# A change to a kernel

A Trainium2 kernel in raw Bass. Each change is traced through the code before it is run; then its result is given, and at the end why.

## The inputs

The reference program's inputs, by name, type and shape:

~~~text
x: float32 [32, 128, 512]
ctx_512: float32 [32, 128, 128]
g_xattn: float32 [1]
g_ffn: float32 [1]
L0_ffn_Wr: float32 [512, 7]
L0_ffn_br: float32 [7]
L0_ffn_gate_bias: float32 [7]
L0_ffn_Wup: float32 [7, 512, 512]
L0_ffn_bup: float32 [7, 512]
L0_ffn_Wgate: float32 [7, 512, 512]
L0_ffn_bgate: float32 [7, 512]
L0_ffn_Wdown: float32 [7, 512, 512]
L0_ffn_bdown: float32 [7, 512]
L0_ffn_Wsu: float32 [512, 512]
L0_ffn_bsu: float32 [512]
L0_ffn_Wsg: float32 [512, 512]
L0_ffn_bsg: float32 [512]
L0_ffn_Wsd: float32 [512, 512]
L0_ffn_bsd: float32 [512]
~~~

## The kernel

This version passes the check below. Parts that the changes do not touch are left out, as marked.

~~~python
import concourse.bass as bass
from concourse import mybir
from contextlib import ExitStack
import numpy as np
F32 = mybir.dt.float32
F16 = mybir.dt.float16
I32 = mybir.dt.int32
ALU = mybir.AluOpType
ACT = mybir.ActivationFunctionType
AX = mybir.AxisListType
P = 128
NB = 32
HID = 512
KT = HID // P
# ... lines 15 to 21 left out
E_R = 7
E_ALL = 8
TT = 256
# ... lines 25 to 27 left out
SLOT_TILES = NB * P * 2 // TT + E_R - 1
SH_TILES = NB * P // TT
SH_A = SH_TILES // 2
# ... lines 31 to 37 stand in the diff
        return
    eng.wait_ge(sem, value)
def program(nc, a, out):
    ctx = ExitStack()
    phase = ExitStack()
    with ctx:
        def sb(name, shape, dt, where=ctx):
            return where.enter_context(nc.sbuf_tensor(name, shape, dt))
        def sem(name):
            return ctx.enter_context(nc.semaphore(name))
# ... lines 48 to 54 stand in the diff
        tri = sb("tri", [P, P], F16)
        one16 = sb("one16", [P, P], F16)
        gts = sb("gts", [P, 2], F32)
        tg = sb("tg", [P, 2], F32)
        st1 = sb("st1", [P, NB, 6], F32)
        mv1 = sb("mv1", [P, NB, 2], F32)
        ln = sb("ln", [P, 6, NB], F32)
        ln2 = sb("ln2", [P, 6, NB], F32)
        st2 = sb("st2", [P, NB, 6], F32)
        mv2 = sb("mv2", [P, NB, 2], F32)
        eps = sb("eps", [P, 1], F32)
        wr32 = sb("wr32", [P, KT, E_R], F32)
# ... lines 67 to 76 stand in the diff
        xn32 = sa("xn32", [P, 2, HID], F32)
        qcat = sa("qcat", [P, 2, NH, 4, D], F16)
        kcat = sa("kcat", [P, 2, NKV, 2, 4, D], F16)
        qT = sa("qT", [P, 2, BLK, P], F16)
        kT = sa("kT", [P, 2, NKV, P], F16)
        negm = sa("negm", [P, 2, UNITS, HPU], F16)
# ... lines 83 to 96 left out
        msum = sa("msum", [P, NB, 8], F16)
        mx = sa("mx", [P, NB], F32)
        rev8 = sa("rev8", [P, 8], F32)
        sel = sa("sel", [P, 2, NB], F32)
        ex = sa("ex", [P, 2, NB], F32)
        e8 = sa("e8", [P, 6, 8], F32)
# ... lines 103 to 111 stand in the diff
        bd = sb("bd", [P, 2, HID], F32)
        xs = sb("xs", [P, 2, 2, 2 * HID], F16)
        xT = sb("xT", [P, 2, 2, KT, TT], F16)
        u32 = sb("u32", [P, 2, KT, TT], F32)
        uhl = sb("uhl", [P, 2, KT, TT], F16)
        sl = sb("sl", [P, KT, TT], F32)
# ... lines 118 to 126 stand in the diff
                  "xn_ready kh_ready qh_ready k_split v_ready q_split tk_done tq0_done tq1_done kT_ready qT0_ready qT1_ready "
                  "plo_g plo_v m_done max_done t_done exp_done pv_done att_ready x1_ready rec_done st2_ready "
                  "w64_ready whi_ready wlo_ready "
# ... lines 130 to 136 stand in the diff
        w_out = [sem(f"w_out{j}") for j in range(2)]
        x2_out = [sem(f"x2_out{j}") for j in range(2)]
# ... lines 139 to 148 stand in the diff
        Ob = PS[3]
        Rb16 = [Rb[:, j, :].bitcast(F16).rearrange("p (n c) -> p n c", c=P) for j in range(2)]
        Obv = [Ob[:, j, 0:(NH // 2) * (D + 1)].rearrange("p (h c) -> p h c", c=D + 1) for j in range(2)]
        LG = PS[0][:, 0, 0:NB * 8].rearrange("p (b e) -> p b e", e=8)
        def over_batches(eng, body):
            body(0, 0, True, False)
            body(0, 1, False, False)
            body(1, 0, False, False)
            with eng.Fori(1, NB // 2 - 1) as i:
# ... lines 158 to 163 stand in the diff
            n = NB // XC
            for c in range(XC):
                sp.dma_start(X[:, c * n:(c + 1) * n, :], xv[:, c * n:(c + 1) * n, :]).then_inc(x_in[c], 16)
                if c == 0:
                    sp.dma_start(C[:, :, :], a["ctx"].rearrange("b t d -> t b d")).then_inc(S["ctx_in"], 16)
                    sp.dma_start(gts[:, 0:1], a["g_xattn"].unsqueeze(0).to_broadcast([P, 1])).then_inc(S["const_in"], 16)
                    sp.dma_start(gts[:, 1:2], a["g_ffn"].unsqueeze(0).to_broadcast([P, 1])).then_inc(S["const_in"], 16)
                    sp.dma_start(brb[:, :], a["br"].unsqueeze(0).to_broadcast([P, E_R])).then_inc(S["const_in"], 16)
                    sp.dma_start(gbb[:, :], a["gbias"].unsqueeze(0).to_broadcast([P, E_R])).then_inc(S["const_in"], 16)
                    sp.dma_start(wr32[:, :, :], a["wr"].rearrange("(k p) e -> p k e", p=P)).then_inc(S["wr_in"], 16)
            def load_w(b, par):
                sp.dma_start(wst[:, par, :, :], a["wall"][b]).then_inc(w_in[par], 16)
            def store_w(half, par, last):
                b = 2 * half + par
                sp.wait_ge(S["wlo_ready"], b + 1)
# ... lines 179 to 185 left out
            with sp.Fori(0, NB // KT - 1) as e:
                for j in range(KT):
                    sp.wait_ge(S["wlo_ready"], KT * e + j + 1)
# ... lines 189 to 193 left out
            def store_x2(i):
                for par in range(2):
                    b = 2 * i + par
                    sp.wait_ge(S["x2l_ready"], b + 1)
                    sp.wait_ge(S["x2h_ready"], b + 1)
                    sp.dma_start(xnd[bass.ds(b * P, P), :], xhl[:, par, :, :].rearrange("p h c -> p (h c)")).then_inc(x2_out[par], 16)
            with sp.Fori(0, NB // 2) as i:
                store_x2(i)
            sp.wait_ge(S["phaseC"], 1)
            for par in range(2):
# ... lines 204 to 276 stand in the diff
            def link(ins):
                cp[0] += 1
                ins.then_inc(S["chainp"], 1)
                g.wait_ge(S["chainp"], cp[0])
# ... lines 281 to 283 left out
            g.affine_select(out=id32[:, :], in_=id32[:, :], compare_op=ALU.not_equal, fill=1.0, base=0,
                            pattern=[[-1, P]], channel_multiplier=1).then_inc(S["id_ready"], 1)
            g.wait_ge(S["id_ready"], 2)
            g.tensor_copy(id16[:, :], id32[:, :]).then_inc(S["id_ready"], 1)
            g.affine_select(out=tri[:, :], in_=one16[:, :], compare_op=ALU.is_gt, fill=0.0, base=0,
                            pattern=[[1, P]], channel_multiplier=-1).then_inc(S["id_ready"], 1)
# ... lines 290 to 292 left out
            g.wait_ge(S["vone"], 4)
            for par in range(2):
                g.memset(kcat[:, par, :, :, 3, 0:1], 1.0).then_inc(S["vone"], 1)
# ... lines 296 to 304 stand in the diff
            g.dma_start(idd.rearrange("(c p) o -> c (p o)", p=P), idr[:, :]).then_inc(S["idz"], 16)
            def split_kq(half, par):
                b = 2 * half + par
                g.wait_ge(S["kh_ready"], b + 1)
                cv = C[:, bass.ds(b, 1), :].rearrange("p o (h d) -> p (o h) d", d=D)
                g.tensor_tensor(kcat[:, par, :, :, 1, :], cv.unsqueeze(2).to_broadcast([P, NKV, 2, D]),
                                kcat[:, par, :, :, 0, :], ALU.subtract).then_inc(S["k_split"], 1)
                g.wait_ge(S["qh_ready"], b + 1)
                g.wait_ge(S["xn_ready"], b + 1)
                g.tensor_tensor(qcat[:, par, :, 0, :], xn32[:, par, :].rearrange("p (h d) -> p h d", d=D),
                                qcat[:, par, :, 1, :], ALU.subtract).then_inc(S["q_split"], 1)
            def low_p(half, par, u):
                g.wait_ge(S["exp_done"], 2 * (UNITS * (2 * half + par) + u + 1))
                g.tensor_tensor(Ps[:, u % 2, 1, :, :], Pt[:, u % 2, :, :], Ps[:, u % 2, 0, :, :], ALU.subtract).then_inc(S["plo_g"], 1)
            def residual(half, par):
                b = 2 * half + par
                g.wait_ge(S["att_ready"], 2 * b + 2)
                xv = X[:, bass.ds(b, 1), :].rearrange("p o c -> p (o c)")
                g.tensor_tensor(xv, xv, att[:, par, :], ALU.add).then_inc(S["x1_ready"], 1)
            def weights_lo(half, par):
                b = 2 * half + par
                g.wait_ge(S["whi_ready"], b + 1)
                g.tensor_tensor(whl[:, par, :, 1, :], wst[:, par, :, :], whl[:, par, :, 0, :], ALU.subtract).then_inc(S["wlo_ready"], 1)
# ... lines 328 to 340 left out
            def low2(i, first):
                for par in range(2):
# ... lines 343 to 345 left out
                    g.tensor_tensor(xhl[:, par, 1, :], xn32[:, par, :], xhl[:, par, 0, :], ALU.subtract).then_inc(S["x2l_ready"], 1)
            low2(0, True)
            with g.Fori(1, NB // 2) as i:
                low2(i, False)
# ... lines 350 to 408 stand in the diff
            act.activation(tg[:, :], gts[:, :], ACT.Tanh).then_inc(S["tanh_done"], 1)
            act.wait_ge(S["id_ready"], 1)
            act.wait_ge(S["var1"], 1)
# ... lines 412 to 416 left out
            def high(half, par):
# ... lines 418 to 424 left out
                act.activation(qcat[:, par, :, 1:3, :], X[:, bass.ds(b, 1), :].rearrange("p o (h d) -> p (o h) d", d=D).unsqueeze(2).to_broadcast([P, NH, 2, D]),
                               ACT.Identity, bias=ln[:, 1, bass.ds(b, 1)], scale=ln[:, 0, bass.ds(b, 1)]).then_inc(S["qh_ready"], 1)
# ... lines 427 to 461 left out
            def norm2(i, first):
                for par in range(2):
# ... lines 464 to 467 left out
                    act.activation(xhl[:, par, 0, :], X[:, bass.ds(b, 1), :].rearrange("p o c -> p (o c)"),
                                   ACT.Identity, bias=ln2[:, 1, bass.ds(b, 1)], scale=ln2[:, 0, bass.ds(b, 1)]).then_inc(S["x2h_ready"], 1)
# ... lines 470 to 473 left out
            act.activation(ex[:, :, :], sel[:, :, :], ACT.Exp).then_inc(S["rt_exp"], 1)
            act.wait_ge(S["phaseC"], 1)
            def evac_x(i, par):
                act.wait_ge(S["xt_done"], 2 * i + 1)
# ... lines 478 to 488 stand in the diff
                                             bias=bb[:, par, 0, m:m + 1], scale=1.0 / WS)
                    ins.then_inc(S["u_ready"], 2 // 2)
            def gate_out(i, par):
                for hf in range(2):
                    act.wait_ge(S["l2_done"], 2 * i + hf + 1)
                    need(act, S["g_ready"], 2 * i - 1 + hf)
                    for m in range(2 * hf, 2 * hf + 2):
# ... lines 496 to 519 stand in the diff
            def link(ins):
                cv[0] += 1
                ins.then_inc(S["chain"], 1)
                v.wait_ge(S["chain"], cv[0])
            n = NB // XC
            v.wait_ge(S["wr_in"], 16)
            v.tensor_scalar(wr32[:, :, :], wr32[:, :, :], WS, None, ALU.mult).then_inc(S["wrs_ready"], 1)
# ... lines 527 to 547 left out
            v.tensor_tensor(wrs[:, 1, :, :], wr32[:, :, :], wrs[:, 0, :, :], ALU.subtract).then_inc(S["wrs_ready"], 1)
            def norm1(half, par):
                b = 2 * half + par
                need(v, S["q_split"], b - 1)
                v.tensor_scalar(xn32[:, par, :], X[:, bass.ds(b, 1), :].rearrange("p o c -> p (o c)"), ln[:, 0, bass.ds(b, 1)],
                                ln[:, 1, bass.ds(b, 1)], ALU.mult, ALU.add).then_inc(S["xn_ready"], 1)
# ... lines 554 to 561 left out
            def maxes(half, par, u):
                k = 2 * (UNITS * (2 * half + par) + u)
                for odd in range(2):
                    v.wait_ge(S["m_done"], k + odd + 1)
                    v.tensor_reduce(negm[:, par, u, odd * 4:odd * 4 + 4], Mb[:, odd, :].rearrange("p (j t) -> p j t", t=CTX),
                                    AX.X, ALU.max, negate=True).then_inc(S["max_done"], 1)
            def low_p(half, par, u):
                v.wait_ge(S["exp_done"], 2 * (UNITS * (2 * half + par) + u + 1))
                v.tensor_tensor(Ps[:, u % 2, 1, :, :], Pt[:, u % 2, :, :], Ps[:, u % 2, 0, :, :], ALU.subtract).then_inc(S["plo_v"], 1)
            def normalise(half, par, hf):
                b = 2 * half + par
                v.wait_ge(S["pv_done"], UNITS * b + 2 * hf + 2)
                v.reciprocal(rec[:, hf, :], Obv[hf][:, :, D]).then_inc(S["rec_done"], 1)
                v.wait_ge(S["rec_done"], 4 * b + 2 * hf + 1)
                v.tensor_scalar(rec[:, hf, :], rec[:, hf, :], tg[:, 0:1], None, ALU.mult).then_inc(S["rec_done"], 1)
                v.wait_ge(S["rec_done"], 4 * b + 2 * hf + 2)
                need(v, S["x1_ready"], b - 1)
                v.tensor_tensor(att[:, par, hf * 256:(hf + 1) * 256].rearrange("p (h d) -> p h d", d=D), Obv[hf][:, :, 0:D],
                                rec[:, hf, :].unsqueeze(2).to_broadcast([P, NH // 2, D]), ALU.mult).then_inc(S["att_ready"], 1)
# ... lines 581 to 625 left out
            def norm2(i, first):
                for par in range(2):
# ... lines 628 to 630 left out
                    v.tensor_scalar(xn32[:, par, :], X[:, bass.ds(b, 1), :].rearrange("p o c -> p (o c)"), ln2[:, 0, bass.ds(b, 1)],
                                    ln2[:, 1, bass.ds(b, 1)], ALU.mult, ALU.add).then_inc(S["x2n_ready"], 1)
# ... lines 633 to 662 left out
            v.tensor_tensor(msum[:, :, :], oh[:, 0, :, :], oh[:, 1, :, :], ALU.add).then_inc(S["rt_mask"], 1)
            link(v.tensor_tensor(mx[:, :], sel[:, 0, :], sel[:, 1, :], ALU.max))
            v.tensor_tensor(sel[:, :, :], sel[:, :, :], mx[:, :].unsqueeze(1).to_broadcast([P, 2, NB]), ALU.subtract).then_inc(S["rt_sel"], 1)
# ... lines 666 to 689 left out
            link(v.tensor_scalar(e8[:, 5, :], e8[:, 5, :], float(TT), None, ALU.mult))
            tot = dst
            link(v.tensor_tensor(tot[:, :, :], src[:, :, :], r1[:, :, :], ALU.subtract))
            link(v.tensor_tensor(tot[:, :, :], tot[:, :, :], over_b(e8[:, 5, :]), ALU.add))
            link(v.tensor_tensor(tot[:, :, :], tot[:, :, :], RNK, ALU.add))
# ... lines 695 to 712 stand in the diff
                need(v, S["l1_done"], 2 * i - 2)
                v.tensor_copy(xT[:, par, :, :, P:TT], PS[3][:, 1, :].bitcast(F16).rearrange("p (h k c) -> p h k c", h=2, k=KT)).then_inc(S["xTv_ready"], 1)
            def split_u(i, par):
                for hf in range(2):
                    ms = slice(2 * hf, 2 * hf + 2)
                    v.wait_ge(S["u_ready"], 2 * i + hf + 1)
                    need(v, S["l2_done"], 2 * i)
                    v.tensor_copy(uhl[:, 0, ms, :], u32[:, par, ms, :]).then_inc(S["uh_ready"], 1)
                    v.wait_ge(S["uh_ready"], 2 * i + hf + 1)
                    v.tensor_tensor(uhl[:, 1, ms, :], u32[:, par, ms, :], uhl[:, 0, ms, :], ALU.subtract).then_inc(S["ul_ready"], 1)
            def gating(i, par):
# ... lines 724 to 777 stand in the diff
            pe.wait_ge(S["vone"], 6)
            def tr_k(half, par):
                b = 2 * half + par
                pe.wait_ge(S["k_split"], b + 1)
                need(pe, S["qT1_ready"], b)
# ... lines 783 to 890 left out
            with pe.Fori(1, NB // 2) as i:
                gates(i, False)
            pe.wait_ge(S["rt_mask"], 1)
            pe.wait_ge(S["exp_done"], 2 * UNITS * NB)
# ... lines 895 to 905 stand in the diff
                    for n in range(2 * KT):
# ... lines 907 to 914 stand in the diff
                        for n, (w, x, k) in enumerate(TERMS):
# ... lines 916 to 930 stand in the diff
                    for n, (w, x, k) in enumerate(TERMS):
# ... lines 932 to 954 stand in the diff
    from concourse import mybir as _mybir
    from concourse.bass_utils import run_bass_kernel_spmd as _run
    def joined(routed, shared):
        return np.concatenate([np.asarray(routed), np.asarray(shared)[None]], axis=0)
# ... lines 959 to 961 left out
    bcol = cols.reshape(E_ALL, 2 * KT, P).transpose(0, 2, 1)
# ... lines 963 to 976 left out
~~~

## The check

Each version is built for the chip and then run in the instruction-level simulator with its race detector on. The run must end, and the outputs must be finite and agree with the reference within bounds. A version can fail by a data race, a semaphore race, a deadlock, NaN or inf, wrong values, a read of memory that it has not written, or a refusal by the build. The simulator fills memory that was never written with NaN and refuses most reads of bytes that still belong to an earlier tile.

## Change 1, to the kernel above

~~~diff
--- before.py
+++ after.py
@@ -31,7 +31,8 @@
 N_TILES = SLOT_TILES + SH_TILES
 SH_B0 = SH_A + SLOT_TILES
 R_COLS = SLOT_TILES * TT // P
-COLS = N_TILES * TT // P
+EARLY = NB * SH_A // SH_TILES
+SB = 4
 XC = 8
 def need(eng, sem, value):
     if isinstance(value, int) and value <= 0:
@@ -48,7 +49,7 @@
         wsc = nc.dram_tensor("wsc", (E_ALL, 3, P, KT * 2 * HID), F16, kind="Internal").ap()
         xnd = nc.dram_tensor("xnd", (NB * P, 2 * HID), F16, kind="Internal").ap()
         idd = nc.dram_tensor("idd", (R_COLS * P, 1), F32, kind="Internal").ap()
-        ysl = nc.dram_tensor("ysl", (COLS * P, HID), F32, kind="Internal").ap()
+        ysl = nc.dram_tensor("ysl", (SH_B0 * TT, HID), F32, kind="Internal").ap()
         X = sb("X", [P, NB, HID], F32)
         id16 = sb("id16", [P, P], F16)
         id32 = sb("id32", [P, P], F32)
@@ -67,10 +68,16 @@
         wrs = sb("wrs", [P, 2, KT, E_R], F16)
         brb = sb("brb", [P, E_R], F32)
         gbb = sb("gbb", [P, E_R], F32)
-        idx = sb("idx", [P, COLS], I32)
-        pos = sb("pos", [P, 2, NB], I32)
+        idx = sb("idx", [P, R_COLS], I32)
+        pos = sb("pos", [P, NB, 2], I32)
         prb = sb("prb", [P, 2, NB], F32)
         etab = sb("etab", [P, N_TILES], I32)
+        chg = sb("chg", [P, N_TILES], I32)
+        tok = sb("tok", [P, NB], F32)
+        idr = sb("idr", [R_COLS, P], F32)
+        rpos = sb("rpos", [P, NB, 2], I32)
+        sct = sb("sct", [P, 2, SB, 2], I32)
+        stk = sb("stk", [P, 2, SB], F32)
         def sa(name, shape, dt):
             return sb(name, shape, dt, phase)
         C = sa("C", [P, NB, NKV * D], F32)
@@ -103,9 +110,6 @@
         i8 = sa("i8", [P, 2, 8], I32)
         it = sa("it", [P, SLOT_TILES], F32)
         ef = sa("ef", [P, 2, SLOT_TILES], F32)
-        tok = sa("tok", [P, NB], F32)
-        idr = sa("idr", [R_COLS, P], F32)
-        ex_i = sa("ex_i", [P, 2, NB], I32)
         phase.close()
         wb = sb("wb", [P, 2, 3, KT, 2, HID], F16)
         bb = sb("bb", [P, 2, 2, KT], F32)
@@ -118,9 +122,11 @@
         g32 = sb("g32", [P, KT, TT], F32)
         ghl = sb("ghl", [P, 2, KT, TT], F16)
         ixr = sb("ixr", [P, 2, 2], I32)
+        ixf = sb("ixf", [P, 4, 2], I32)
         yb = sb("yb", [P, 2, 2, HID], F32)
-        yg = sb("yg", [P, 2, 3, HID], F32)
-        ob = sb("ob", [P, 2, HID], F32)
+        yg = sb("yg", [P, 4, 2, HID], F32)
+        ys = sb("ys", [P, 2, HID], F32)
+        ob = sb("ob", [P, 4, HID], F32)
         PS = [ctx.enter_context(nc.psum_tensor(f"PS{i}", [P, 2, 512], F32)) for i in range(4)]
         S = {}
         for n in ("ctx_in const_in wr_in id0 id_ready ones_ready vone tanh_done tg_free var1 std1 ln1_ready chain chainp "
@@ -130,7 +136,7 @@
                   "var2 std2 ln2_ready x2n_ready x2h_ready x2l_ready t2_done x2T_ready gate_done wrs_ready wrh_ready "
                   "rt_mask rt_cnt rt_sel rt_exp rt_pos rt_etab idz id_scat id_load idT idx_ready phaseC "
                   "xt_done xTa_ready xTv_ready l1_done l2_done l3_done u_ready uh_ready ul_ready s_ready g_ready gh_ready gl_ready y_ready "
-                  "ix_ready cmb_done").split():
+                  "ix_ready sct_ready cx").split():
             S[n] = sem(n)
         x_in = [sem(f"x_in{c}") for c in range(XC)]
         w_in = [sem(f"w_in{j}") for j in range(2)]
@@ -139,10 +145,13 @@
         wl_in = [[sem(f"wl_in{l}{j}") for j in range(2)] for l in range(3)]
         bi_in = [sem(f"bi_in{j}") for j in range(2)]
         xs_in = [sem(f"xs_in{j}") for j in range(2)]
+        xg_in = [sem(f"xg_in{j}") for j in range(2)]
         y_out = [sem(f"y_out{j}") for j in range(2)]
-        yg_in = [sem(f"yg_in{j}") for j in range(2)]
-        ysh_in = [sem(f"ysh_in{j}") for j in range(2)]
-        o_out = [sem(f"o_out{j}") for j in range(2)]
+        scat = [sem(f"scat{j}") for j in range(2)]
+        yg_in = [sem(f"yg_in{j}") for j in range(4)]
+        ys_in = [sem(f"ys_in{j}") for j in range(2)]
+        cmb = [sem(f"cmb{j}") for j in range(4)]
+        o_out = [sem(f"o_out{j}") for j in range(4)]
         block = ctx.enter_context(nc.Block())
         Mb, Tb = PS[0], PS[1]
         Rb = PS[2]
@@ -158,6 +167,28 @@
                 body(i, 1, False, False)
                 body(i + 1, 0, False, False)
             body(NB // 2 - 1, 1, False, True)
+        def loads(half):
+            if isinstance(half, int):
+                return min(max(1, half - SH_A // 2 + 2), SLOT_TILES // 2 + 2)
+            return half - SH_A // 2 + 2
+        def tokens(half, shared=None):
+            if shared is None:
+                shared = not SH_A // 2 <= half < SH_B0 // 2
+            if not shared:
+                return xg_in, 32 * (half - SH_A // 2 + 1)
+            late = isinstance(half, int) and half < SH_A // 2 or shared == "early"
+            return xs_in, 32 * (half + 1 if late else half - SLOT_TILES // 2 + 1)
+        def over_tiles(tile):
+            first, second = SH_A // 2, SH_B0 // 2
+            peeled = [0], [first - 1], [second - 1, second], [N_TILES // 2 - 1]
+            loops = [(lambda h: 1, lambda h: tokens(h, "early")), (loads, lambda h: tokens(h, False)),
+                     (lambda h: loads(N_TILES), lambda h: tokens(h, "late"))]
+            for n, halves in enumerate(peeled):
+                for half in halves:
+                    for par in range(2):
+                        tile(half, par, loads, tokens)
+                if n < 3:
+                    yield halves[-1] + 1, peeled[n + 1][0], *loops[n]
         @block.sync
         def _(sp):
             xv = a["x"].rearrange("b p d -> p b d")
@@ -204,73 +235,87 @@
                 sp.wait_ge(w_out[par], 16 * (NB // 2))
             def expert(i):
                 return sp.value_load(etab[0:1, bass.ds(i, 1)], min_val=0, max_val=E_ALL - 1)
-            def load_layer(l, e, par):
+            def other(i):
+                return {"cond": sp.value_load(chg[0:1, bass.ds(i, 1)], min_val=0, max_val=1)}
+            def load_layer(l, e, par, cond):
                 sp.dma_start(wb[:, par, l, :, :, :].rearrange("p k h c -> p (k h c)"),
-                             wsc[bass.ds(e, 1), l].rearrange("o p r -> (o p) r")).then_inc(wl_in[l][par], 16)
-            def load_bias(e, par):
+                             wsc[bass.ds(e, 1), l].rearrange("o p r -> (o p) r"), **cond).then_inc(wl_in[l][par], 16)
+            def load_bias(e, par, cond):
                 sp.dma_start(bb[:, par, :, :].rearrange("p l k -> p (l k)"),
-                             a["bcol"][bass.ds(e, 1)].rearrange("o p r -> (o p) r")).then_inc(bi_in[par], 16)
-                sp.dma_start(bd[:, par, :], a["bdown"][bass.ds(e, 1), :].to_broadcast([P, HID])).then_inc(bi_in[par], 16)
+                             a["bcol"][bass.ds(e, 1)].rearrange("o p r -> (o p) r"), **cond).then_inc(bi_in[par], 16)
+                sp.dma_start(bd[:, par, :], a["bdown"][bass.ds(e, 1), :].to_broadcast([P, HID]), **cond).then_inc(bi_in[par], 16)
             def store_y(i, par):
                 sp.wait_ge(S["y_ready"], 2 * i + 2)
                 sp.dma_start(ysl[bass.ds(i * TT, TT), :].rearrange("(t p) c -> p t c", p=P), yb[:, par, :, :]).then_inc(y_out[par], 16)
+            def load_x(i, par, b):
+                need(sp, S["xt_done"], 2 * i - 2)
+                for t in range(2):
+                    sp.dma_start(xs[:, par, t, :], xnd[bass.ds((b + t) * P, P), :]).then_inc(xs_in[par], 16)
+            always = {}
             for i in range(2):
-                e = expert(i)
-                load_bias(e, i)
+                load_x(i, i, 2 * i)
                 for l in range(3):
-                    load_layer(l, e, i)
-            e = expert(2)
-            sp.wait_ge(S["l1_done"], 2)
-            load_layer(0, e, 0)
-            def tile(i, par, more2, more3):
-                if more2:
-                    e2 = expert(i + 2)
-                if more3:
+                    load_layer(l, E_R, i, always)
+                    if l == 0:
+                        load_bias(E_R, i, always)
+            with sp.Fori(0, SH_A // 2 - 1) as h:
+                for par in range(2):
+                    load_x(2 * h + par + 2, par, 4 * h + 2 * par + 4)
+                    store_y(2 * h + par, par)
+            def turn(i, par, cond2, cond3, xb=None):
+                e2 = expert(i + 2)
+                k2 = cond2(i + 2)
+                if cond3 is not None:
                     e3 = expert(i + 3)
-                if more2:
-                    sp.wait_ge(S["l2_done"], 2 * i + 2)
-                    load_layer(1, e2, par)
-                if more3:
+                    k3 = cond3(i + 3)
+                sp.wait_ge(S["l2_done"], 2 * i + 2)
+                load_layer(1, e2, par, k2)
+                if xb is not None:
+                    load_x(i + 2, par, xb)
+                if cond3 is not None:
                     sp.wait_ge(S["l1_done"], 2 * i + 4)
-                    load_layer(0, e3, 1 - par)
-                if more2:
-                    sp.wait_ge(S["l3_done"], 2 * i + 2)
-                    load_layer(2, e2, par)
+                    load_layer(0, e3, 1 - par, k3)
+                sp.wait_ge(S["l3_done"], 2 * i + 2)
+                load_layer(2, e2, par, k2)
                 store_y(i, par)
-                if more2:
-                    load_bias(e2, par)
-            with sp.Fori(0, N_TILES // 2 - 2) as h:
-                tile(2 * h, 0, True, True)
-                tile(2 * h + 1, 1, True, True)
-            for i in range(N_TILES - 4, N_TILES):
-                tile(i, i % 2, i + 2 < N_TILES, i + 3 < N_TILES)
-            for par in range(2):
-                sp.wait_ge(y_out[par], 16 * (N_TILES // 2))
-            def load_sh(b, base, par):
-                sp.dma_start(yg[:, par, 2, :], ysl[bass.ds(base + b * P, P), :]).then_inc(ysh_in[par], 16)
-            def put(b, par):
-                sp.wait_ge(S["cmb_done"], b + 1)
-                sp.dma_start(out[b].rearrange("p c -> p c") if isinstance(b, int) else out[bass.ds(b, 1)].rearrange("o p c -> (o p) c"),
-                             ob[:, par, :]).then_inc(o_out[par], 16)
-            load_sh(0, 0, 0)
-            load_sh(1, 0, 1)
-            half = NB // 2
-            with sp.Fori(0, half // 2 - 1) as h:
-                for par in range(2):
-                    put(2 * h + par, par)
-                    load_sh(2 * h + par + 2, 0, par)
-            off = SH_B0 * TT - half * P
-            for par in range(2):
-                put(half - 2 + par, par)
-                load_sh(half + par, off, par)
-            with sp.Fori(half // 2, half - 1) as h:
-                for par in range(2):
-                    put(2 * h + par, par)
-                    load_sh(2 * h + par + 2, off, par)
-            for par in range(2):
-                put(NB - 2 + par, par)
-            for par in range(2):
-                sp.wait_ge(o_out[par], 16 * (NB // 2))
+                load_bias(e2, par, k2)
+            def yes(i):
+                return always
+            e = expert(SH_A)
+            sp.wait_ge(S["l1_done"], 2 * SH_A - 2)
+            load_layer(0, e, 0, always)
+            turn(SH_A - 2, 0, yes, yes)
+            turn(SH_A - 1, 1, yes, other)
+            with sp.Fori(SH_A // 2, SH_B0 // 2 - 1) as h:
+                for par in range(2):
+                    turn(2 * h + par, par, other, other)
+            turn(SH_B0 - 2, 0, other, other, EARLY)
+            turn(SH_B0 - 1, 1, other, None, EARLY + 2)
+            def early_rows(n):
+                for k in range(2):
+                    need(sp, cmb[k], n)
+                    sp.dma_start(ys[:, k, :], ysl[bass.ds((2 * n + k) * P, P), :]).then_inc(ys_in[k], 16)
+            def puts(n):
+                for slot in range(4):
+                    sp.wait_ge(cmb[slot], n + 1)
+                    b = 2 * n + slot % 2 + (EARLY if slot >= 2 else 0)
+                    sp.dma_start(out[bass.ds(b, 1)].rearrange("o p c -> (o p) c"), ob[:, slot, :]).then_inc(o_out[slot], 16)
+            n_late = SH_TILES - SH_A
+            load_x(SH_B0 + 2, 0, EARLY + 4)
+            early_rows(0)
+            def late(j, par, more):
+                if more:
+                    load_x(SH_B0 + j + 2, par, EARLY + 2 * j + 4)
+                puts(j - 1)
+                early_rows(j)
+            with sp.Fori(0, n_late // 2 - 2) as h:
+                late(2 * h + 1, 1, True)
+                late(2 * h + 2, 0, True)
+            for j in range(n_late - 3, n_late):
+                late(j, j % 2, j + 2 < n_late)
+            puts(n_late - 1)
+            for slot in range(4):
+                sp.wait_ge(o_out[slot], 16 * n_late)
         @block.gpsimd
         def _(g):
             cp = [0]
@@ -296,9 +341,6 @@
             g.iota(tok[:, :], pattern=[[P, NB]], base=0, channel_multiplier=1, allow_small_or_imprecise_dtypes=True).then_inc(S["id_ready"], 1)
             g.iota(rev8[:, :], pattern=[[-1, 8]], base=8, channel_multiplier=0, allow_small_or_imprecise_dtypes=True).then_inc(S["id_ready"], 1)
             g.iota(it[:, :], pattern=[[1, SLOT_TILES]], base=0, channel_multiplier=0, allow_small_or_imprecise_dtypes=True).then_inc(S["id_ready"], 1)
-            ca = SH_A * TT // P
-            g.iota(idx[:, 0:ca], pattern=[[P, ca]], base=0, channel_multiplier=1).then_inc(S["idx_ready"], 1)
-            g.iota(idx[:, COLS - ca:COLS], pattern=[[P, ca]], base=ca * P, channel_multiplier=1).then_inc(S["idx_ready"], 1)
             g.memset(etab[:, 0:SH_A], E_R).then_inc(S["idx_ready"], 1)
             g.memset(etab[:, SH_B0:N_TILES], E_R).then_inc(S["idx_ready"], 1)
             link(g.memset(idr[:, :], 0.0))
@@ -350,59 +392,58 @@
             g.wait_ge(S["idz"], 16)
             g.wait_ge(S["rt_pos"], 1)
             g.wait_ge(S["id_ready"], 7)
-            for b in range(NB):
-                for k in range(2):
-                    g.indirect_dma_start(out=idd, out_offset=bass.IndirectOffsetOnAxis(ap=ex_i[:, k, b:b + 1], axis=0),
-                                         in_=tok[:, b:b + 1], in_offset=None).then_inc(S["id_scat"], 16)
+            def scatter(h, first):
+                for j in range(2):
+                    if not first:
+                        g.wait_ge(scat[j], 16 * 2 * SB * h)
+                        g.nop(nofuse=True)
+                    g.tensor_copy(sct[:, j, :, :], rpos[:, bass.ds((2 * h + j) * SB, SB), :]).then_inc(S["sct_ready"], 1)
+                    g.tensor_copy(stk[:, j, :], tok[:, bass.ds((2 * h + j) * SB, SB)]).then_inc(S["sct_ready"], 1)
+                    g.wait_ge(S["sct_ready"], 4 * h + 2 * j + 2)
+                    g.nop(nofuse=True)
+                    for b in range(SB):
+                        for k in range(2):
+                            g.indirect_dma_start(out=idd, out_offset=bass.IndirectOffsetOnAxis(ap=sct[:, j, b, k:k + 1], axis=0),
+                                                 in_=stk[:, j, b:b + 1], in_offset=None).then_inc(scat[j], 16)
+            scatter(0, True)
+            with g.Fori(1, NB // SB // 2) as h:
+                scatter(h, False)
+            for j in range(2):
+                g.wait_ge(scat[j], 16 * NB)
+            g.dma_start(idr[:, :], idd.rearrange("(c p) o -> c (p o)", p=P)).then_inc(S["id_load"], 16)
             for par in range(2):
                 g.wait_ge(x2_out[par], 16 * (NB // 2))
-            g.wait_ge(S["id_scat"], 16 * 2 * NB)
-            g.dma_start(idr[:, :], idd.rearrange("(c p) o -> c (p o)", p=P)).then_inc(S["id_load"], 16)
-            g.wait_ge(S["idx_ready"], 5)
             g.wait_ge(S["phaseC"], 1)
+            g.wait_ge(S["idx_ready"], 3)
             def gather(i, par):
-                need(g, S["xt_done"], 2 * i - 2)
+                g.wait_ge(S["xt_done"], 2 * i - 2)
                 g.nop(nofuse=True)
-                g.tensor_copy(ixr[:, par, :], idx[:, bass.ds(2 * i, 2)]).then_inc(S["ix_ready"], 1)
-                g.wait_ge(S["ix_ready"], i + 1)
+                g.tensor_copy(ixr[:, par, :], idx[:, bass.ds(2 * (i - SH_A), 2)]).then_inc(S["ix_ready"], 1)
+                g.wait_ge(S["ix_ready"], i - SH_A + 1)
                 g.nop(nofuse=True)
                 for t in range(2):
                     g.indirect_dma_start(out=xs[:, par, t, :], out_offset=None, in_=xnd,
-                                         in_offset=bass.IndirectOffsetOnAxis(ap=ixr[:, par, t:t + 1], axis=0)).then_inc(xs_in[par], 16)
-            def g_lo(i):
-                for hf in range(2):
-                    g.wait_ge(S["gh_ready"], 2 * i + hf + 1)
-                    g.tensor_tensor(ghl[:, 1, 2 * hf:2 * hf + 2, :], g32[:, 2 * hf:2 * hf + 2, :],
-                                    ghl[:, 0, 2 * hf:2 * hf + 2, :], ALU.subtract).then_inc(S["gl_ready"], 1)
-            gather(0, 0)
-            gather(1, 1)
-            g_lo(0)
-            gather(2, 0)
-            with g.Fori(0, N_TILES // 2 - 2) as h:
-                g_lo(2 * h + 1)
-                gather(2 * h + 3, 1)
-                g_lo(2 * h + 2)
-                gather(2 * h + 4, 0)
-            g_lo(N_TILES - 3)
-            gather(N_TILES - 1, 1)
-            g_lo(N_TILES - 2)
-            g_lo(N_TILES - 1)
+                                         in_offset=bass.IndirectOffsetOnAxis(ap=ixr[:, par, t:t + 1], axis=0)).then_inc(xg_in[par], 16)
+            with g.Fori(SH_A // 2, SH_B0 // 2) as h:
+                for par in range(2):
+                    gather(2 * h + par, par)
             for par in range(2):
-                g.wait_ge(y_out[par], 16 * (N_TILES // 2))
-            def fetch(b, par):
-                g.nop(nofuse=True)
-                g.tensor_copy(ixr[:, par, :].unsqueeze(2), pos[:, :, bass.ds(b, 1)]).then_inc(S["ix_ready"], 1)
-                g.wait_ge(S["ix_ready"], N_TILES + b + 1)
-                g.nop(nofuse=True)
-                for k in range(2):
-                    g.indirect_dma_start(out=yg[:, par, k, :], out_offset=None, in_=ysl,
-                                         in_offset=bass.IndirectOffsetOnAxis(ap=ixr[:, par, k:k + 1], axis=0)).then_inc(yg_in[par], 16)
-            fetch(0, 0)
-            fetch(1, 1)
-            with g.Fori(1, NB // 2) as h:
-                for par in range(2):
-                    g.wait_ge(S["cmb_done"], 2 * h + par - 1)
-                    fetch(2 * h + par, par)
+                g.wait_ge(y_out[par], 16 * (SH_B0 // 2))
+            def fetch(n):
+                for slot in range(4):
+                    b = 2 * n + slot % 2 + (EARLY if slot >= 2 else 0)
+                    if not isinstance(n, int):
+                        g.wait_ge(cmb[slot], n)
+                        g.nop(nofuse=True)
+                    g.tensor_copy(ixf[:, slot, :].unsqueeze(1), pos[:, bass.ds(b, 1), :]).then_inc(S["ix_ready"], 1)
+                    g.wait_ge(S["ix_ready"], SLOT_TILES + 4 * n + slot + 1)
+                    g.nop(nofuse=True)
+                    for k in range(2):
+                        g.indirect_dma_start(out=yg[:, slot, k, :], out_offset=None, in_=ysl,
+                                             in_offset=bass.IndirectOffsetOnAxis(ap=ixf[:, slot, k:k + 1], axis=0)).then_inc(yg_in[slot], 16)
+            fetch(0)
+            with g.Fori(1, SH_TILES - SH_A) as n:
+                fetch(n)
         @block.scalar
         def _(act):
             act.wait_ge(S["const_in"], 64)
@@ -478,11 +519,11 @@
                 need(act, S["l1_done"], 2 * i - 2)
                 act.activation(xT[:, par, :, :, 0:P], PS[3][:, 0, :].bitcast(F16).rearrange("p (h k c) -> p h k c", h=2, k=KT),
                                ACT.Copy).then_inc(S["xTa_ready"], 1)
-            def up_out(i, par):
+            def up_out(i, par, n_loads):
                 for hf in range(2):
                     act.wait_ge(S["l1_done"], 2 * i + hf + 1)
                     if hf == 0:
-                        act.wait_ge(bi_in[par], 32 * (i // 2 + 1) if isinstance(i, int) else i_half[0] * 32 + 32)
+                        act.wait_ge(bi_in[par], 32 * n_loads)
                         need(act, S["g_ready"], 2 * i - 2)
                     for m in range(2 * hf, 2 * hf + 2):
                         ins = act.activation(u32[:, par, m, :], PS[0][:, hf, bass.ds((m % 2) * TT, TT)], ACT.Identity,
@@ -496,24 +537,20 @@
                         ins = act.activation(sl[:, m, :], PS[1][:, hf, bass.ds((m % 2) * TT, TT)], ACT.Silu,
                                              bias=bb[:, par, 1, m:m + 1], scale=1.0 / WS)
                     ins.then_inc(S["s_ready"], 1)
-            i_half = [0]
             evac_x(0, 0)
-            up_out(0, 0)
-            def tile(half, par, last):
+            up_out(0, 0, 1)
+            def tile(half, par, loads_of, tokens_of):
                 i = 2 * half + par
+                last = isinstance(i, int) and i == N_TILES - 1
                 if not last:
                     evac_x(i + 1, 1 - par)
                 gate_out(i, par)
                 if not last:
-                    i_half[0] = half + par
-                    up_out(i + 1, 1 - par)
-            tile(0, 0, False)
-            tile(0, 1, False)
-            with act.Fori(1, N_TILES // 2 - 1) as h:
-                tile(h, 0, False)
-                tile(h, 1, False)
-            tile(N_TILES // 2 - 1, 0, False)
-            tile(N_TILES // 2 - 1, 1, True)
+                    up_out(i + 1, 1 - par, loads_of(half + par))
+            for lo, hi, *of in over_tiles(tile):
+                with act.Fori(lo, hi) as h:
+                    tile(h, 0, *of)
+                    tile(h, 1, *of)
         @block.vector
         def _(v):
             cv = [0]
@@ -695,18 +732,17 @@
             for k in range(2):
                 link(v.tensor_tensor(r1[:, :, :], tot[:, :, :], oh[:, k, :, :], ALU.mult))
                 link(v.tensor_reduce(sel[:, k, :], r1[:, :, :], AX.X, ALU.add))
-            v.tensor_copy(ex_i[:, :, :], sel[:, :, :]).then_inc(S["rt_pos"], 1)
+            v.tensor_copy(rpos[:, :, :].rearrange("p b k -> p k b"), sel[:, :, :]).then_inc(S["rt_pos"], 1)
             link(v.tensor_scalar(sel[:, :, :], sel[:, :, :], float(SH_A * TT), None, ALU.add))
-            link(v.tensor_copy(pos[:, :, :], sel[:, :, :]))
+            link(v.tensor_copy(pos[:, :, :].rearrange("p b k -> p k b"), sel[:, :, :]))
             link(v.memset(ef[:, 0, :], 0.0))
             for e in range(E_R):
                 link(v.scalar_tensor_tensor(out=ef[:, (e + 1) % 2, :], in0=it[:, :], scalar=e8[:, ends, e:e + 1],
                                             in1=ef[:, e % 2, :], op0=ALU.is_ge, op1=ALU.add))
             link(v.tensor_scalar(ef[:, 0, :], ef[:, E_R % 2, :], float(E_R - 1), None, ALU.min))
             link(v.tensor_copy(etab[:, SH_A:SH_B0], ef[:, 0, :]))
-            v.wait_ge(S["idT"], 1)
-            v.tensor_copy(idx[:, SH_A * TT // P:COLS - (SH_TILES - SH_A) * TT // P], PS[0][:, 1, 0:R_COLS]).then_inc(S["idx_ready"], 1)
-            v.wait_ge(S["idx_ready"], 5)
+            v.wait_ge(S["idx_ready"], 2)
+            link(v.tensor_tensor(chg[:, 2:N_TILES], etab[:, 2:N_TILES], etab[:, 0:N_TILES - 2], ALU.not_equal))
             v.memset(mx[:, :], 0.0).then_inc(S["phaseC"], 1)
             def evac_x(i, par):
                 v.wait_ge(S["xt_done"], 2 * i + 2)
@@ -724,54 +760,78 @@
                 for hf in range(2):
                     ms = slice(2 * hf, 2 * hf + 2)
                     v.wait_ge(S["s_ready"], 2 * i + hf + 1)
-                    need(v, S["gl_ready"], 2 * i)
                     v.tensor_tensor(g32[:, ms, :], sl[:, ms, :], u32[:, par, ms, :], ALU.mult).then_inc(S["g_ready"], 1)
                     v.wait_ge(S["g_ready"], 2 * i + hf + 1)
                     need(v, S["l3_done"], 2 * i)
                     v.tensor_copy(ghl[:, 0, ms, :], g32[:, ms, :]).then_inc(S["gh_ready"], 1)
-            def down_out(i, par, half):
+                    v.wait_ge(S["gh_ready"], 2 * i + hf + 1)
+                    v.tensor_tensor(ghl[:, 1, ms, :], g32[:, ms, :], ghl[:, 0, ms, :], ALU.subtract).then_inc(S["gl_ready"], 1)
+            def down_out(i, par, stored):
                 for t in range(2):
                     v.wait_ge(S["l3_done"], 2 * i + t + 1)
-                    if t == 0 and not (isinstance(i, int) and i < 2):
-                        v.wait_ge(y_out[par], 16 * half)
+                    if t == 0:
+                        need(v, y_out[par], 16 * stored)
                     v.scalar_tensor_tensor(out=yb[:, par, t, :], in0=PS[2][:, t, :], scalar=1.0 / WS, in1=bd[:, par, :],
                                            op0=ALU.mult, op1=ALU.add).then_inc(S["y_ready"], 1)
+            def step_of(n, k):
+                for slot in range(4):
+                    b = 2 * n + slot % 2 + (EARLY if slot >= 2 else 0)
+                    xv = X[:, bass.ds(b, 1), :].rearrange("p o c -> p (o c)")
+                    if k < 2:
+                        if k == 0:
+                            v.wait_ge(yg_in[slot], 32 * n + 32)
+                        else:
+                            v.wait_ge(S["cx"], 8 * n + slot + 1)
+                        v.scalar_tensor_tensor(out=xv, in0=yg[:, slot, k, :], scalar=prb[:, k, bass.ds(b, 1)], in1=xv,
+                                               op0=ALU.mult, op1=ALU.add).then_inc(S["cx"], 1)
+                        continue
+                    v.wait_ge(S["cx"], 8 * n + 4 + slot + 1)
+                    if slot < 2:
+                        v.wait_ge(ys_in[slot], 16 * n + 16)
+                    else:
+                        v.wait_ge(S["y_ready"], 2 * (SH_B0 + n) + 2)
+                    need(v, o_out[slot], 16 * n)
+                    shared = ys[:, slot, :] if slot < 2 else yb[:, yb_par[0], slot - 2, :]
+                    v.scalar_tensor_tensor(out=ob[:, slot, :], in0=shared, scalar=tg[:, 1:2], in1=xv,
+                                           op0=ALU.mult, op1=ALU.add).then_inc(cmb[slot], 1)
+            yb_par = [0]
             evac_x(0, 0)
             split_u(0, 0)
-            def tile(half, par, last):
+            def tile(half, par, stored, beside=None):
                 i = 2 * half + par
+                last = isinstance(i, int) and i == N_TILES - 1
                 if not last:
                     evac_x(i + 1, 1 - par)
                 gating(i, par)
+                if beside is not None:
+                    step_of(beside, 0)
                 if not last:
                     split_u(i + 1, 1 - par)
-                down_out(i, par, half)
-            tile(0, 0, False)
-            tile(0, 1, False)
-            with v.Fori(1, N_TILES // 2 - 1) as h:
-                tile(h, 0, False)
-                tile(h, 1, False)
-            tile(N_TILES // 2 - 1, 0, False)
-            tile(N_TILES // 2 - 1, 1, True)
-            def combine(h, first):
-                for par in range(2):
-                    b = 2 * h + par
-                    xv = X[:, bass.ds(b, 1), :].rearrange("p o c -> p (o c)")
-                    v.wait_ge(yg_in[par], 32 * h + 32)
-                    v.scalar_tensor_tensor(out=xv, in0=yg[:, par, 0, :], scalar=prb[:, 0, bass.ds(b, 1)], in1=xv,
-                                           op0=ALU.mult, op1=ALU.add).then_inc(S["rec_done"], 1)
-                    v.wait_ge(S["rec_done"], 4 * NB + 2 * b + 1)
-                    v.scalar_tensor_tensor(out=xv, in0=yg[:, par, 1, :], scalar=prb[:, 1, bass.ds(b, 1)], in1=xv,
-                                           op0=ALU.mult, op1=ALU.add).then_inc(S["rec_done"], 1)
-                    v.wait_ge(S["rec_done"], 4 * NB + 2 * b + 2)
-                    v.wait_ge(ysh_in[par], 16 * h + 16)
-                    if not first:
-                        v.wait_ge(o_out[par], 16 * h)
-                    v.scalar_tensor_tensor(out=ob[:, par, :], in0=yg[:, par, 2, :], scalar=tg[:, 1:2], in1=xv,
-                                           op0=ALU.mult, op1=ALU.add).then_inc(S["cmb_done"], 1)
-            combine(0, True)
-            with v.Fori(1, NB // 2) as h:
-                combine(h, False)
+                if beside is not None:
+                    yb_par[0] = 1 - par
+                    step_of(beside, 1)
+                    step_of(beside, 2)
+                down_out(i, par, stored)
+            for par in range(2):
+                tile(0, par, 0)
+            with v.Fori(1, SH_A // 2 - 1) as h:
+                for par in range(2):
+                    tile(h, par, h)
+            v.wait_ge(S["idT"], 1)
+            v.tensor_copy(idx[:, :], PS[2][:, 0, 0:R_COLS]).then_inc(S["idx_ready"], 1)
+            with v.Fori(SH_A // 2 - 1, SH_B0 // 2) as h:
+                for par in range(2):
+                    tile(h, par, h)
+            tile(SH_B0 // 2, 0, SH_B0 // 2)
+            tile(SH_B0 // 2, 1, SH_B0 // 2, 0)
+            with v.Fori(SH_B0 // 2 + 1, N_TILES // 2 - 1) as h:
+                for par in range(2):
+                    tile(h, par, SH_B0 // 2, 2 * h + par - SH_B0 - 1)
+            for par in range(2):
+                tile(N_TILES // 2 - 1, par, SH_B0 // 2, N_TILES - 2 + par - SH_B0 - 1)
+            yb_par[0] = (N_TILES - 1) % 2
+            for k in range(3):
+                step_of(SH_TILES - SH_A - 1, k)
         @block.tensor
         def _(pe):
             pe.wait_ge(S["id_ready"], 4)
@@ -895,11 +955,9 @@
             mv = msum[:, :, :].rearrange("p b e -> p (b e)")
             pe.matmul(PS[1][:, 0, 0:NB * 8], tri[:, :], mv, start=True, stop=True).then_inc(S["rt_cnt"], 1)
             pe.matmul(PS[1][:, 1, 0:NB * 8], one16[:, :], mv, start=True, stop=True).then_inc(S["rt_cnt"], 1)
-            pe.wait_ge(S["id_load"], 16)
-            pe.transpose(PS[0][:, 1, 0:R_COLS], idr[:, :], id32[0:R_COLS, 0:R_COLS]).then_inc(S["idT"], 1)
             pe.wait_ge(S["phaseC"], 1)
-            def tr_x(i, par, half):
-                pe.wait_ge(xs_in[par], 32 * (half + 1))
+            def tr_x(i, par, come):
+                pe.wait_ge(come[0][par], come[1])
                 for t in range(2):
                     need(pe, S["xTv_ready"] if t else S["xTa_ready"], i)
                     src = PS[3][:, t, :].bitcast(F16).rearrange("p (n c) -> p n c", c=P)
@@ -907,8 +965,8 @@
                         ins = pe.transpose(src[:, n, :], xs[:, par, t, n * P:(n + 1) * P], id16[:, :])
                     ins.then_inc(S["xt_done"], 1)
             TERMS = [(w, x, k) for w, x in ((0, 0), (0, 1), (1, 0)) for k in range(KT)]
-            def feature_layer(l, bank, rhs, i, par, half, free, done):
-                pe.wait_ge(wl_in[l][par], 16 * (half + 1))
+            def feature_layer(l, bank, rhs, i, par, n_loads, free, done):
+                pe.wait_ge(wl_in[l][par], 16 * n_loads)
                 for hf in range(2):
                     need(pe, free, 2 * i - 1 + hf)
                     for m in range(2 * hf, 2 * hf + 2):
@@ -916,15 +974,15 @@
                             ins = pe.matmul(bank[:, hf, (m % 2) * TT:(m % 2 + 1) * TT], wb[:, par, l, k, w, m * P:(m + 1) * P],
                                             rhs(x, k), start=(n == 0), stop=(n == len(TERMS) - 1))
                     ins.then_inc(done, 1)
-            def up(i, par, half):
+            def up(i, par, n_loads):
                 pe.wait_ge(S["xTa_ready"], i + 1)
                 pe.wait_ge(S["xTv_ready"], i + 1)
-                feature_layer(0, PS[0], lambda x, k: xT[:, par, x, k, :], i, par, half, S["u_ready"], S["l1_done"])
-            def gate_l(i, par, half):
+                feature_layer(0, PS[0], lambda x, k: xT[:, par, x, k, :], i, par, n_loads, S["u_ready"], S["l1_done"])
+            def gate_l(i, par, n_loads):
                 pe.wait_ge(S["ul_ready"], 2 * i + 2)
-                feature_layer(1, PS[1], lambda x, k: uhl[:, x, k, :], i, par, half, S["s_ready"], S["l2_done"])
-            def down(i, par, half):
-                pe.wait_ge(wl_in[2][par], 16 * (half + 1))
+                feature_layer(1, PS[1], lambda x, k: uhl[:, x, k, :], i, par, n_loads, S["s_ready"], S["l2_done"])
+            def down(i, par, n_loads):
+                pe.wait_ge(wl_in[2][par], 16 * n_loads)
                 pe.wait_ge(S["gl_ready"], 2 * i + 2)
                 for t in range(2):
                     need(pe, S["y_ready"], 2 * i - 1 + t)
@@ -932,23 +990,27 @@
                         ins = pe.matmul(PS[2][:, t, :], ghl[:, x, k, t * P:(t + 1) * P], wb[:, par, 2, k, w, :],
                                         start=(n == 0), stop=(n == len(TERMS) - 1))
                     ins.then_inc(S["l3_done"], 1)
-            tr_x(0, 0, 0)
-            up(0, 0, 0)
-            def tile(half, par, last):
+            tr_x(0, 0, tokens(0))
+            up(0, 0, 1)
+            def tile(half, par, loads_of, tokens_of):
                 i = 2 * half + par
-                if not last:
-                    tr_x(i + 1, 1 - par, half + par)
-                gate_l(i, par, half)
-                if not last:
-                    up(i + 1, 1 - par, half + par)
-                down(i, par, half)
-            tile(0, 0, False)
-            tile(0, 1, False)
-            with pe.Fori(1, N_TILES // 2 - 1) as h:
-                tile(h, 0, False)
-                tile(h, 1, False)
-            tile(N_TILES // 2 - 1, 0, False)
-            tile(N_TILES // 2 - 1, 1, True)
+                last = isinstance(i, int) and i == N_TILES - 1
+                if isinstance(i, int) and i == SH_A - 2:
+                    pe.wait_ge(S["id_load"], 16)
+                    pe.wait_ge(S["y_ready"], 2 * i)
+                    pe.transpose(PS[2][:, 0, 0:R_COLS], idr[:, :], id32[0:R_COLS, 0:R_COLS]).then_inc(S["idT"], 1)
+                if not last:
+                    tr_x(i + 1, 1 - par, tokens_of(half + par))
+                gate_l(i, par, loads_of(half))
+                if not last:
+                    up(i + 1, 1 - par, loads_of(half + par))
+                if isinstance(i, int) and i == SH_A - 2:
+                    pe.wait_ge(S["idx_ready"], 3)
+                down(i, par, loads_of(half))
+            for lo, hi, *of in over_tiles(tile):
+                with pe.Fori(lo, hi) as h:
+                    tile(h, 0, *of)
+                    tile(h, 1, *of)
 def kernel(x, ctx_512, g_xattn, g_ffn, L0_ffn_Wr, L0_ffn_br, L0_ffn_gate_bias, L0_ffn_Wup, L0_ffn_bup, L0_ffn_Wgate,
            L0_ffn_bgate, L0_ffn_Wdown, L0_ffn_bdown, L0_ffn_Wsu, L0_ffn_bsu, L0_ffn_Wsg, L0_ffn_bsg, L0_ffn_Wsd, L0_ffn_bsd):
     import concourse.bacc as _bacc
~~~

### Trace

1. Hunks in order.
- Constants: `EARLY`, `SB`; `COLS` goes.
- DRAM `ysl` is cut to `SH_B0 * TT` rows.
- `idx`, `pos` reshaped; `chg`, `rpos`, `sct`, `stk` new; `tok`, `idr` leave the phase region; `ex_i` goes.
- `yg`, `ob` grow; `ys`, `ixf` new.
- Semaphores `xg_in`, `scat`, `ys_in`, `cmb`, `sct_ready`, `cx`; `yg_in` and `o_out` become four each.
- Helpers `loads`, `tokens`, `over_tiles`.
- SP: `load_x`, conditional weight loads, interleaved output.
- Pool: looped scatter, gathers for routed tiles only, `fetch` by four slots; the `x2_out` waits move.
- ACT: new counts. DVE: `pos`/`rpos` views, `chg`, later `idx` copy, low half of g, `step_of`. PE: `idr` transpose into PS[2] at tile 6.

2. Constants: SLOT_TILES = 38, SH_TILES = 16, SH_A = 8, SH_B0 = 46, N_TILES = 54, R_COLS = 76, EARLY = 16, eight late tiles. `ysl` keeps tiles 0..45; `store_y` ends at 45. Closed.

3. Space. X 65536, wb 49152, bb+bd 4160, xs+xT+u32 24576, uhl+sl+g32+ghl 16384, yb 8192, yg 16384, ys 4096, ob 8192 give 196672 bytes. Printed small persistent tensors add about 7.4 KB: near 204100 against about 212,800. The visible total fits.

4. Weight counts. Each parity gets one initial load, then `turn` for tiles 6..45 gives 20 more: 21. `loads(0)` = 1, `loads(3)` = 1, `loads(4)` = 2, `loads(22)` = 20, `loads(23)` = 21, `loads(54)` = 21. Tile 8 needs the second load, tile 46 the 21st. In `Fori(4, 22)` the value is h - 2, so 2..19. Layer 0 of tile 8 is explicit, and 9..47 come from `cond3`. The counts agree. `chg` is read from column 10 to 47, and DVE writes 2..53 before phaseC. A conditional load must still increment its semaphore when skipped; nothing printed contradicts that.

5. Token counts. `xs_in[0]` gets 32 each for tiles 0, 2, 4, 6 (128), then tile 46 gives 160; `tokens(23)` = 32*(23-19+1) = 160. `xg_in` for tile 8 is 32. Slot reuse: `load_x(2)` waits `xt_done` 2, `gather(8)` waits 14, `load_x(46)` waits 90, each the end of the tile two before. Closed.

6. Tile 6 and `idr`. Can PE, DVE and Pool wait in a ring? PE waits `id_load` 16 and `y_ready` 12 (tiles 0..5), then transposes. DVE finishes its loop h=1,2, waits `idT` and copies, `idx_ready` going 2 to 3. PE waits 3 only before `down(6)`. From PE and DVE, Pool needs only `rt_pos` for the scatter. No ring; PS[2] is free after `y_ready` 12.

7. Scatter. Per slot j, 8 DMAs per h and 4 values of h: 32 DMAs, 512 = `16 * NB`. Reuse waits `16*2*SB*h` = 128h, all of that slot. `sct_ready` is 4h+2j+2. `rpos`, `tok`, `sct`, `stk` lie outside the phase. Clean.

8. Late combine. Tile i ≥ 47 has n = i - 47 and reads `yb` of tile i - 1, parity `1 - par`, after `y_ready` 2*(46+n)+2. `cx`: step 0 reaches 8n+4, step 1 waits 8n+slot+1, step 2 waits 8n+5+slot. `fetch` counts 38+4n+slot+1 and waits `cmb` n. SP `late(1)` loads tile 49, puts n=0, reads rows for n=1; DVE computes n=0 in tile 47, whose `split_u(48)` needs only tile 48, already loaded. Last: j = 5 loads tile 53, j = 6, 7 load none, `puts(7)` follows. `o_out` ends at 128 = 16*8. No cycle.

9. `down_out` for tiles 46 on waits y_out 16*23, all that was stored. Early `ysl` rows are covered because SP has seen `y_ready` of tile 45, and DVE had waited y_out 16*22 by then. The low half of g moves to DVE behind `gh_ready` and `l3_done` 2i. Closed.

10. The moved waits. Before, Pool waited `x2_out[par]` to 16*16, then issued the `idr` load; `id_load` led to `idT`, to `idx_ready` 5, to phaseC. So phaseC implied that every store out of `xhl` had finished. Now DVE waits only `idx_ready` 2 (two early Pool memsets) before `v.memset(mx...).then_inc(S["phaseC"], 1)`. What else carries x2_out into phaseC?

11. On SP, after `store_x2` comes `wait_ge(phaseC, 1)` and then only the `w_out` waits. `store_x2` waits `x2l_ready` and `x2h_ready`, which show that `xhl` is filled, not that its store has read it. Pool still waits x2_out, but after the scatter, and its effect reaches SP only through the gather for tile 8. Reuse waits in the left-out norm2/low2 lines could cover stores up to b = 29, never b = 30 and 31.

12. Does this touch `xnd`? Early `load_x` reads rows of b 0..15, so the last two stores are not its source, and late rows follow the tile 8 chain. If the left-out reuse waits exist, `xnd` is ordered.

13. Does `xhl` share bytes? Its declaration falls in left-out lines 83 to 96, between `negm = sa(...)` and `msum = sa(...)`, so it is very probably a phase tensor. After `phase.close()` wb, bb, bd, xs, xT, u32, uhl, sl, g32, ghl, yb take about 102 KB from the same base, all written in tiles 0..7. A store of b = 30 or 31 reading `xhl` has no ordering against whichever of them lies there. Both may be DMAs from SP, but the Trainium skill's DMA page says two DMAs on one queue are not ordered in completion, and only the full semaphore count is the author's ordering; it does grant that, within one SDMA engine's queue, a later descriptor's completion implies earlier reads have finished. A checker that honours that FIFO might accept it. A wait on x2_out in the left-out DVE or PE lines cannot be excluded.

14. Weighing. Counts, slots and rings come out consistent. The remaining fault is the lost link from the last `xhl` stores to phaseC: a write-after-read race on reused SBUF, with no printed line closing it. The forecast is a data race, with real doubt from the unseen lines and from how queue order is treated.

Verdict before the run: it fails with a data race (chance of passing: 45 in 100).

### Result

The version passed the check.

## Why change 1 passed

A near version failed with a data race:

~~~text
RaceCondition: Single-core race (core 0)
WRITE(ixr) without proper synchronization with prior op READ(ixr) that updates yg_in0 to 16, but this WRITE only waited on yg_in0 >= 0.
Prior Instruction I-1493 :  PL DMACopy out=[dt.float32@yg_set:[[4096, 128], [1, 512]]] in=[dt.float32@ysl_set:[[512, 11776], [1, 512]], dt.int32@ixr_set:[[4, 128], [1, 1]], R[Pool_last_index_1491]] queue=qPoolDynamic mode=Copy oob_is_err=True cce_op=AluOpType.bypass single_packet=False ant_dge_precooked=False  update:S[yg_in0]+=16
Current Instruction I-1506 :  PL TensorCopy out=[dt.int32@ixr_set:[[4, 128], [1, 2]]] in=[dt.int32@pos_set+32:[[64, 128], [1, 2]]]  update:S[ix_ready]++1
~~~

From that version to this one:

~~~diff
--- before.py
+++ after.py
@@ -123,4 +123,5 @@
         ghl = sb("ghl", [P, 2, KT, TT], F16)
         ixr = sb("ixr", [P, 2, 2], I32)
+        ixf = sb("ixf", [P, 4, 2], I32)
         yb = sb("yb", [P, 2, 2, HID], F32)
         yg = sb("yg", [P, 4, 2, HID], F32)
@@ -435,10 +436,10 @@
                         g.wait_ge(cmb[slot], n)
                         g.nop(nofuse=True)
-                    g.tensor_copy(ixr[:, slot % 2, :].unsqueeze(1), pos[:, bass.ds(b, 1), :]).then_inc(S["ix_ready"], 1)
+                    g.tensor_copy(ixf[:, slot, :].unsqueeze(1), pos[:, bass.ds(b, 1), :]).then_inc(S["ix_ready"], 1)
                     g.wait_ge(S["ix_ready"], SLOT_TILES + 4 * n + slot + 1)
                     g.nop(nofuse=True)
                     for k in range(2):
                         g.indirect_dma_start(out=yg[:, slot, k, :], out_offset=None, in_=ysl,
-                                             in_offset=bass.IndirectOffsetOnAxis(ap=ixr[:, slot % 2, k:k + 1], axis=0)).then_inc(yg_in[slot], 16)
+                                             in_offset=bass.IndirectOffsetOnAxis(ap=ixf[:, slot, k:k + 1], axis=0)).then_inc(yg_in[slot], 16)
             fetch(0)
             with g.Fori(1, SH_TILES - SH_A) as n:
~~~

The exposed place is inside one trip of `fetch`; the message shows it on the first. Four index copies and eight indirect DMAs are issued in a trip with no wait on any of that trip's DMAs. The guard `if not isinstance(n, int)` is not the cause, because the wait that it skips at `n` equal to 0 would ask for `cmb[slot]` at 0, and on later trips `cmb[slot]` at n covers only earlier trips. A DMA reads its offsets after issue, so here, with no wait on the trip's DMAs, each slot needs its own index bytes. `ixf = sb("ixf", [P, 4, 2], I32)` and `ixf[:, slot, :]` give them.

The near version used `ixr[:, slot % 2, :]`, so slot 2 overwrote slot 0's pair. The message names that case: I-1493 is a slot 0 gather that updates `yg_in0` to 16. I-1506 is a copy from `pos_set+32`, which is block 16 (`EARLY`) times two entries, hence slot 2. The wait on `ix_ready` orders only the copies.

With one row per slot, the reuse across trips is covered too: `cmb[slot]` at n follows the DVE wait `yg_in[slot]` at 32n, the full count of all 2n gathers of that slot, so their offset reads are over. The deciding rule comes from the message and the code: an offset read ends with the DMA's completion, which here its own semaphore shows. The DMA page agrees that only the full increment proves completion. That the pass also holds on a chip is not run.

The trace in hindsight. Step 8 came closest: it recorded "`fetch` counts 38+4n+slot+1 and waits `cmb` n" but never asked who still reads the index bytes when the next slot of the same trip is copied, which that wait does not cover. The four-row `ixf` and `ixf[:, slot, :]` would have closed the question.

Steps 10 to 14 went wrong by turning a lost link into the verdict. It is true that printed `phaseC` no longer follows `x2_out`. Step 13, however, took the place of `xhl` as "very probably a phase tensor" and assumed that some new tensor lies over it with no other order. Neither its declaration nor the left-out waits are printed, so no race followed from printed lines, and the step itself named queue order as a possible cover. The run reported no such race. Which line or placement covers it is not shown, and a simulator pass does not settle it for a chip.

The other counts hold on recount, 196672 bytes and 21 weight loads included.

To carry over. When a gather loop goes from two slots to four and its reuse wait covers only earlier trips, check that the index buffer fed to each indirect DMA also has four slots, because a wait on the index copy does not show that the DMA has read it.
